# A change to a kernel

A Trainium2 kernel in raw Bass. Each change is traced through the code before it is run; then its result is given, and at the end why.

## The inputs

The reference program's inputs, by name, type and shape:

~~~text
x: float32 [8, 256, 128]
ctx_1024: float32 [8, 64, 128]
mask_SxS2_bk0: bool [256, 64]
L0_attn_Uq: float32 [8, 16, 32]
L0_attn_Vq: float32 [8, 32, 16]
L0_attn_bq: float32 [8, 16]
L0_attn_Uk: float32 [8, 16, 32]
L0_attn_Vk: float32 [8, 32, 16]
L0_attn_bk: float32 [8, 16]
L0_attn_Uv: float32 [8, 16, 32]
L0_attn_Vv: float32 [8, 32, 16]
L0_attn_bv: float32 [8, 16]
L0_xattn_Wq: float32 [128, 128]
L0_xattn_bq: float32 [128]
L0_xattn_Wk: float32 [128, 128]
L0_xattn_bk: float32 [128]
L0_xattn_Wv: float32 [128, 128]
L0_xattn_bv: float32 [128]
L0_xattn_Wo: float32 [128, 128]
L0_xattn_bo: float32 [128]
L0_ffn_router_w: float32 [8, 128]
L0_ffn_experts_bias: float32 [8]
L0_ffn_w1: float32 [8, 128, 256]
L0_ffn_w3: float32 [8, 128, 256]
L0_ffn_w2: float32 [8, 256, 128]
L0_ffn_sw1: float32 [1, 128, 256]
L0_ffn_sw3: float32 [1, 128, 256]
L0_ffn_sw2: float32 [1, 256, 128]
~~~

## The kernel

This version passes the check below. Parts that the changes do not touch are left out, as marked.

~~~python
from contextlib import ExitStack
import concourse.bass as bass
from concourse import mybir
from concourse.alu_op_type import AluOpType as ALU
F32 = mybir.dt.float32
BF16 = mybir.dt.bfloat16
U32 = mybir.dt.uint32
U8 = mybir.dt.uint8
ACT = mybir.ActivationFunctionType
AX_X = mybir.AxisListType.X
P = 128
B, S, D = 8, 256, 128
QT = S // P
NT = B * QT
H1, DH1, R1 = 8, 16, 32
H2, DH2, SK = 16, 8, 64
PAIRS = H2 // 2
E, HF = 8, 256
CH = HF // P
GT = 512
NG = B * S // GT
NE = E + 1
EPS = 1e-5
SCALE1 = 1.0 / DH1 ** 0.5
SCALE2 = 1.0 / DH2 ** 0.5
MASKED = -(2.0 ** 100)
TERMS = [3, 2, 1]
NTERM = sum(TERMS)
K1 = NTERM * DH1
M1 = K1
# ... lines 31 to 34 left out
SPLIT_STEPS = 3
LN_STEPS = 9
LN_STATS = 7
STAGES = 5
FIRST_FULL, LAST_FULL = STAGES, B - 1
N_STEPS = B + STAGES - 1
def pipeline(eng, step):
    def at(s):
        return [s - k if 0 <= s - k < B else None for k in range(STAGES)]
    for s in range(FIRST_FULL):
        step(at(s))
    with eng.Fori(FIRST_FULL, LAST_FULL + 1) as s:
        step([s - k for k in range(STAGES)])
    for s in range(LAST_FULL + 1, N_STEPS):
        step(at(s))
def on(b):
    return b is not None
def wait_alone(eng, sem, value, carrier):
    eng.wait_ge(sem, value)
    if not isinstance(value, int):
        eng.sem_inc(carrier, 1)
def decoder_kernel(nc, t):
    ctx = ExitStack()
    with ctx:
        def sb(name, shape, dt=F32):
            return ctx.enter_context(nc.sbuf_tensor(name, shape, dt))
        def pb(name, shape, dt=F32):
            return ctx.enter_context(nc.psum_tensor(name, shape, dt))
        def sem(name):
            return ctx.enter_context(nc.semaphore(name))
# ... lines 65 to 69 left out
        wqkv = sb("wqkv", [P, 3, P])
# ... lines 71 to 79 left out
        xTv = sb("xTv", [P, S])
        xT = sb("xT", [P, S])
# ... lines 82 to 91 left out
        qS = sb("qS", [K1M, 2, H1, S], BF16)
# ... lines 93 to 96 left out
        vaug = sb("vaug", [P, QT, H1, 32])
# ... lines 98 to 100 left out
        probs2 = sb("probs2", [P, 4, 2 * S])
# ... lines 102 to 110 left out
        mrow1 = sb("mrow1", [2 * H1, S], BF16)
        mrow2 = sb("mrow2", [2 * H2, S], BF16)
        o1s = sb("o1s", [P, 2, S])
# ... lines 114 to 154 left out
        ps_exp = [pb(f"ps_exp{i}", [P, 512]) for i in range(3)]
        ps_pv = pb("ps_pv", [P, 512])
        ps_in = pb("ps_in", [P, 512])
        ps_post = pb("ps_post", [P, 512])
        dram_qk = nc.dram_tensor("qk_parts", [B, 2, 3, P, S], BF16).ap()
        dram_q2 = nc.dram_tensor("q2_parts", [B, 3, P, S], BF16).ap()
        dram_k2 = nc.dram_tensor("k2_parts", [3, P, B * SK], BF16).ap()
        names = """loaded_low loaded_wx loaded_x loaded_xv loaded_res loaded_ffn
# ... lines 163 to 167 left out
            q2_ready q2_kept q2_split q2_out q2_stacked
            xmax_ready xmax_done m2_split m2T_ready m2T_kept m2_stacked
            xsc_ready xexp_done pv2_done o2_kept o2T_ready ln2 att2T_ready att2T_kept wo_ready rstd2
            x2T_ready x2T_kept
            lg_ready route gap_exp up_ready silu_done hid_done down_ready acc_done ln3 rstd3 stored carrier""".split()
        s = {n: sem(n) for n in names}
        block = ctx.enter_context(nc.Block())
        class Steps:
            def __init__(self, eng, name, base=0):
                self.eng, self.sem, self.base, self.k = eng, s[name], base, 0
            def inc(self, ins):
                ins.then_inc(self.sem, 1)
                self.k += 1
            def wait(self):
                wait_alone(self.eng, self.sem, self.base + self.k, s["carrier"])
            def then(self, ins):
                self.inc(ins)
                self.wait()
        def tiles_of(buf, b):
            return buf[:, bass.ds(b * QT, QT), :]
        def tokens_of(buf, b, n=S):
            return buf[:, bass.ds(b * n, n)]
        @block.sync
        def _(sp):
            def load(dst, src, name):
                sp.dma_start(dst, src).then_inc(s[name], 16)
            load(ident[:], t["ident"], "loaded_low")
            load(headmask[:], t["headmask"], "loaded_low")
            load(lowV[:], t["lowV"], "loaded_low")
            load(lowU[:], t["lowU"], "loaded_low")
            load(bqk[:], t["bqk"], "loaded_low")
            load(maskT[:], t["maskT"], "loaded_low")
            load(wx[:], t["wx"], "loaded_wx")
            load(bx[:], t["bx"], "loaded_wx")
            load(ctxT[:], t["ctxT"], "loaded_wx")
            load(xres[:], t["x"].rearrange("(n p) d -> p n d", p=P), "loaded_res")
            load(bvB[:], t["bv1"].partition_broadcast(P), "loaded_res")
            load(boB[:], t["bo"].partition_broadcast(P), "loaded_res")
            load(kS[M1:K1M, :, :, :].rearrange("p a h t -> p (a h t)").bitcast(F32), t["onesrow"][:, 0:H1 * S],
                 "rows_loaded")
            load(k2S[K2:K2M, :, :].rearrange("p h t -> p (h t)").bitcast(F32), t["onesrow"], "rows_loaded")
            def stack_q(rows, parts, dh, name):
                at = 0
                for a, n in enumerate(TERMS):
                    src = parts[a].rearrange("(d h) t -> d (h t)", d=dh)
                    load(rows(at * dh, n * dh), src.unsqueeze(0).to_broadcast([n, dh, src.shape[1]]), name)
                    at += n
            def stack_k(rows, parts, dh, name):
                at = 0
                for n in TERMS:
                    load(rows(at * dh, n * dh), parts[0:n].rearrange("a (d h) t -> (a d) (h t)", d=dh), name)
                    at += n
            def rows_of(buf, first=0):
                return lambda at, n: buf[first + at:first + at + n].rearrange("p h t -> p (h t)")
            load(xT[:], t["xT"][:, 0:S], "loaded_x")
            def step(b):
                b0, b1, b2, b3, b4 = b
                if on(b0):
                    if on(b1):
                        wait_alone(sp, s["v_ready"], b1 + 1, s["carrier"])
                    load(xTv[:], t["xT"][:, bass.ds(b0 * S, S)], "loaded_xv")
                if on(b3):
                    wait_alone(sp, s["q2_out"], 16 * (b3 + 1), s["carrier"])
                    if on(b4):
                        wait_alone(sp, s["xsc_ready"], 4 * (b4 + 1), s["carrier"])
                    stack_q(rows_of(q2S, C2), dram_q2[b3], DH2, "q2_stacked")
                if on(b0):
                    wait_alone(sp, s["qk_ready"], b0 + 1, s["carrier"])
                    load(xT[:], t["xT"][:, bass.ds((b0 + 1) % B * S, S)], "loaded_x")
                if on(b1):
                    wait_alone(sp, s["mT_kept"], b1 + 1, s["carrier"])
                    load(qS[M1:M1 + 2, b1 % 2, :, :].rearrange("p h t -> p (h t)"), mrow1[:], "m_stacked")
                if on(b0):
                    wait_alone(sp, s["qk_split"], SPLIT_STEPS * (b0 + 1), s["carrier"])
                    load(dram_qk[b0].rearrange("j a p t -> p (j a) t"),
                         qkparts[:].rearrange("p j a t -> p (j a) t"), "qk_out")
                if on(b0):
                    wait_alone(sp, s["qk_out"], 16 * (b0 + 1), s["carrier"])
                    if not isinstance(b0, int) or b0 >= 2:
                        wait_alone(sp, s["sc_ready"], H1 * (b0 - 1), s["carrier"])
                    stack_q(rows_of(qS[:, b0 % 2]), dram_qk[b0, 0], DH1, "qk_stacked")
                    stack_k(rows_of(kS[:, b0 % 2]), dram_qk[b0, 1], DH1, "qk_stacked")
                if on(b3):
                    wait_alone(sp, s["m2T_kept"], b3 + 1, s["carrier"])
                    load(q2S[K2:K2 + 2, :, :].rearrange("p h t -> p (h t)"), mrow2[:], "m2_stacked")
                if on(b2):
                    wait_alone(sp, s["q2_split"], SPLIT_STEPS * (b2 + 1), s["carrier"])
                    load(dram_q2[b2].rearrange("a p t -> p a t"), q2parts[:], "q2_out")
                if isinstance(b0, int) and b0 == 1:
                    sp.wait_ge(s["k2_split"], SPLIT_STEPS)
                    load(dram_k2.rearrange("a p t -> p a t"), k2parts, "k2_out")
                    sp.wait_ge(s["k2_out"], 16)
                    stack_k(rows_of(k2S, C2), dram_k2, DH2, "k2_stacked")
            pipeline(sp, step)
            outv = t["out"].rearrange("(n p) d -> p n d", p=P)
            for n in range(NT // 4):
                sp.wait_ge(s["ln3"], 4 + NT + 4 * (n + 1))
                load(outv[:, 4 * n:4 * n + 4, :], yout[:, 4 * n:4 * n + 4, :], "stored")
            sp.wait_ge(s["stored"], 16 * (NT // 4))
        @block.gpsimd
        def _(pool):
            g = nc.gpsimd
            g.memset(vaug[:], 0.0).then_inc(s["rows_set"], 1)
            g.memset(v2aug[:], 0.0).then_inc(s["rows_set"], 1)
            pool.wait_ge(s["rows_set"], 2)
            g.memset(vaug[:, :, :, DH1:DH1 + 1], 1.0).then_inc(s["rows_set"], 1)
            g.memset(neghalf[:], -0.5).then_inc(s["rows_set"], 1)
            g.memset(nh3[:], -0.5).then_inc(s["rows_set"], 1)
            g.memset(cw[:, :, E:NE], 1.0).then_inc(s["rows_set"], 1)
            def load_expert_weights(i):
                dst, routed, shared = ((w1, "w1", "sw1"), (w3, "w3", "sw3"), (w2, "w2", "sw2"))[i]
                pool.dma_start(dst[:, 0:E], t[routed]).then_inc(s["loaded_ffn"], 16)
                pool.dma_start(dst[:, E:NE], t[shared]).then_inc(s["loaded_ffn"], 16)
            def load_router():
                pool.dma_start(rwT[:], t["rwT"]).then_inc(s["loaded_ffn"], 16)
                pool.dma_start(ebB[:], t["ebias"].partition_broadcast(P)).then_inc(s["loaded_ffn"], 16)
                pool.dma_start(iotaE[:], t["iotaE"]).then_inc(s["loaded_ffn"], 16)
            def split(st, src, hi, mid, lo, rest):
                st.inc(g.tensor_tensor(mid, src, hi, ALU.subtract))
                st.then(g.tensor_tensor(rest, src, hi, ALU.subtract))
                st.then(g.tensor_tensor(lo, rest, mid, ALU.subtract))
            def split_k2():
                pool.wait_ge(s["k2_kept"], 2)
                split(Steps(pool, "k2_split"), k2_32, *(k2parts[:, a, :] for a in range(3)), k2rest)
            def add_value_bias():
                pool.wait_ge(s["loaded_res"], 48)
                g.tensor_tensor(xres[:], xres[:], bvB[:].unsqueeze(1).to_broadcast([P, NT, P]),
                                ALU.add).then_inc(s["res_set"], 1)
            def rstd(ln, name, b, mv, ve, rs):
                wait_alone(pool, s[ln], LN_STEPS * b + LN_STATS, s["carrier"])
                st = Steps(pool, name, 2 * b)
                st.then(g.tensor_scalar(ve[:], mv[:, :, 1], EPS, None, ALU.add))
                st.inc(g.tensor_tensor(rs[:], ve[:], neghalf[:], ALU.pow))
            def step(b):
                b0, b1, b2, b3, b4 = b
                if on(b0):
                    wait_alone(pool, s["qk_kept"], b0 + 1, s["carrier"])
                    wait_alone(pool, s["qk_out"], 16 * b0, s["carrier"])
                    split(Steps(pool, "qk_split", SPLIT_STEPS * b0), qk32[:].rearrange("p (j t) -> p j t", j=2),
                          *(qkparts[:, :, a, :] for a in range(3)), qkrest[:].rearrange("p (j t) -> p j t", j=2))
                    if isinstance(b0, int) and b0 == 0:
                        split_k2()
                        add_value_bias()
                    if isinstance(b0, int) and b0 in (1, 2, 3):
                        load_expert_weights(b0 - 1)
                        if b0 == 3:
                            load_router()
                if on(b2):
                    rstd("ln1", "rstd1", b2, mv1, ve1, rs1)
                if on(b4):
                    rstd("ln2", "rstd2", b4, mv2, ve2, rs2)
                if on(b2):
                    wait_alone(pool, s["ln1"], LN_STEPS * (b2 + 1), s["carrier"])
                    g.tensor_tensor(tiles_of(xres, b2), x1[:],
                                    boB[:].unsqueeze(1).to_broadcast([P, QT, P]), ALU.add).then_inc(s["res1"], 1)
                    wait_alone(pool, s["q2_kept"], 2 * (b2 + 1), s["carrier"])
                    wait_alone(pool, s["q2_out"], 16 * b2, s["carrier"])
                    split(Steps(pool, "q2_split", SPLIT_STEPS * b2), q2_32[:], *(q2parts[:, a, :] for a in range(3)),
                          q2rest[:])
                if on(b4):
                    wait_alone(pool, s["ln2"], LN_STEPS * (b4 + 1), s["carrier"])
                    g.tensor_copy(tiles_of(acc, b4), x2[:]).then_inc(s["acc_set"], 1)
            pipeline(pool, step)
# ... lines 331 to 335 left out
        def _(pe):
# ... lines 337 to 343 left out
            pe.wait_ge(s["w_kept"], 1)
            def context():
                pe.wait_ge(s["loaded_wx"], 48)
                mm(ps_post[:], wx[:, 1, :], ctxT[:], start=True, stop=True).then_inc(s["k2_ready"], 1)
                for b in range(B):
                    for a in range(2):
                        m = mm(ps_exp[b // 4][64 * a:64 * a + 64, (b % 4) * P:(b % 4 + 1) * P],
                               ctxT[:, b * SK:(b + 1) * SK], wx[:, 2, :], start=True, stop=True,
                               tile_position=(0, 64 * a))
                m.then_inc(s["v2_ready"], 1)
            def max_tile(b, i):
                if i >= 2:
                    pe.wait_ge(s["max_done"], H1 * b + i - 1)
                qt, hp = divmod(i, H1 // 2)
                for j in range(2):
                    h = 2 * hp + j
                    m = mm(ps_max[i % 2][:, j * S:(j + 1) * S], qS[0:K1, b % 2, h, qt * P:(qt + 1) * P],
                           kS[0:K1, b % 2, h, :], start=True, stop=True)
                m.then_inc(s["max_ready"], 1)
            def score_tile(b, h):
                if h >= 3:
                    pe.wait_ge(s["exp_done"], H1 * b + h - 2)
                for kt in range(QT):
                    m = mm(ps_exp[(4 + h) % 3][:, kt * S:(kt + 1) * S], kS[:, b % 2, h, kt * P:(kt + 1) * P],
                           qS[:, b % 2, h, :], start=True, stop=True)
                m.then_inc(s["sc_ready"], 1)
            def pv_group(b, g):
                pe.wait_ge(s["exp_done"], H1 * b + 4 * g + 4)
                for kt in range(QT):
                    for j in range(4):
                        h = 4 * g + j
                        m = mm(ps_pv[32 * j:32 * j + 32, g * S:(g + 1) * S], vaug[:, kt, h, :],
                               probs1[:, h, kt * S:(kt + 1) * S], start=kt == 0, stop=kt == QT - 1,
                               tile_position=(0, 32 * j))
                m.then_inc(s["pv1_done"], 1)
            def xscore_tile(b, i):
                if i == 0:
                    pe.wait_ge(s["k2cur_set"], b + 1)
                if i == 3:
                    pe.wait_ge(s["xexp_done"], 4 * b + 1)
                for pr in range(2):
                    for a in range(2):
                        h = 4 * i + 2 * pr + a
                        m = mm(ps_exp[i % 3][64 * a:64 * a + 64, pr * S:(pr + 1) * S],
                               k2cur[:, h, :], q2S[:, h, :], start=True, stop=True,
                               tile_position=(0, 64 * a))
                m.then_inc(s["xsc_ready"], 1)
            def xpv_group(b, g):
                pe.wait_ge(s["v2cur_set"], b + 1)
                pe.wait_ge(s["xexp_done"], 4 * b + 2 * g + 2)
                for j in range(4):
                    pr = 4 * g + j
                    m = mm(ps_pv[32 * j:32 * j + 32, g * S:(g + 1) * S], v2cur[:, pr, :],
                           probs2[:, pr // 2, (pr % 2) * S:(pr % 2 + 1) * S], start=True, stop=True,
                           tile_position=(0, 32 * j))
                m.then_inc(s["pv2_done"], 1)
            def xmax_tile(b, i):
                if i >= 2:
                    pe.wait_ge(s["xmax_done"], 4 * b + i - 1)
                qt, hh = divmod(i, 2)
                for j in range(8):
                    h = 8 * hh + j
                    m = mm(ps_max[(i + 1) % 2][:, j * SK:(j + 1) * SK], q2S[0:K2, h, qt * P:(qt + 1) * P],
                           k2S[0:K2, h, bass.ds(b * SK, SK)], start=True, stop=True)
                m.then_inc(s["xmax_ready"], 1)
            def transpose_heads(b, src, name):
                for qt in range(QT):
                    for g in range(2):
                        c = (qt * 2 + g) * P
                        m = tr(ps_post[:, c:c + P], src[:, g, qt * P:(qt + 1) * P], ident[:])
                m.then_inc(s[name], 1)
            def transpose_tiles(src, name):
                for qt in range(QT):
                    m = tr(ps_post[:, qt * P:(qt + 1) * P], src(qt), ident[:])
                m.then_inc(s[name], 1)
            def transpose_max(mneg, n, name):
                for qt in range(QT):
                    m = tr(ps_max[0].bitcast(BF16)[0:n, qt * P:(qt + 1) * P], mneg[:, qt, :], identb[:])
                m.then_inc(s[name], 1)
            def step(b):
                b0, b1, b2, b3, b4 = b
                if on(b1):
                    pe.wait_ge(s["qk_kept"], b1 + 1)
                    pe.wait_ge(s["loaded_xv"], 16 * (b1 + 1))
                    for qt in range(QT):
                        m = mm(ps_in[:, qt * P:(qt + 1) * P], xTv[:, qt * P:(qt + 1) * P], wqkv[:, 2, :],
                               start=True, stop=True)
                    m.then_inc(s["v_ready"], 1)
                if on(b1):
                    pe.wait_ge(s["qk_stacked"], 16 * 6 * (b1 + 1))
                    if on(b3) and (not isinstance(b3, int) or b3 >= 1):
                        pe.wait_ge(s["m2T_kept"], b3)
                    max_tile(b1, 0)
                    max_tile(b1, 1)
                if on(b2):
                    pe.wait_ge(s["o1_kept"], b2 + 1)
                    if not isinstance(b2, int) or b2 >= 1:
                        pe.wait_ge(s["q2_kept"], 2 * b2)
                    if on(b4):
                        pe.wait_ge(s["x2T_kept"], b4)
                    transpose_heads(b2, o1s, "o1T_ready")
                if on(b4):
                    pe.wait_ge(s["m2_stacked"], 16 * (b4 + 1))
                for i in range(3):
                    if on(b4):
                        xscore_tile(b4, i)
                    if on(b1):
                        max_tile(b1, i + 2)
                if on(b4):
                    xscore_tile(b4, 3)
                if on(b0):
                    if on(b1):
                        pe.wait_ge(s["v_kept"], b1 + 1)
                    pe.wait_ge(s["loaded_x"], 16 * (b0 + 1))
                    for i in range(2):
                        m = mm(ps_in[:, i * S:(i + 1) * S], wqkv[:, i, :], xT[:], start=True, stop=True)
                    m.then_inc(s["qk_ready"], 1)
                    if isinstance(b0, int) and b0 == 0:
                        context()
                if on(b4):
                    xpv_group(b4, 0)
                if on(b1):
                    max_tile(b1, 5)
                if on(b4):
                    xpv_group(b4, 1)
                if on(b1):
                    max_tile(b1, 6)
                    max_tile(b1, 7)
                if on(b4):
                    pe.wait_ge(s["o2_kept"], b4 + 1)
                    if on(b2):
                        pe.wait_ge(s["ln1"], LN_STEPS * b2 + 2)
                    else:
                        pe.wait_ge(s["x2T_kept"], b4)
                    transpose_heads(b4, o2s, "o2T_ready")
                if on(b1):
                    pe.wait_ge(s["m_split"], 2 * (b1 + 1))
                    transpose_max(mneg1, 2 * H1, "mT_ready")
                if on(b3):
                    pe.wait_ge(s["q2_stacked"], 16 * 3 * (b3 + 1))
                    if isinstance(b3, int) and b3 == 0:
                        pe.wait_ge(s["mask_set"], 2)
                        pe.wait_ge(s["k2_stacked"], 16 * 3)
                        pe.wait_ge(s["rows_loaded"], 32)
                    xmax_tile(b3, 0)
                if on(b4):
                    pe.wait_ge(s["ln2"], LN_STEPS * b4 + 2)
                    transpose_tiles(lambda qt: att2[:, qt * H2:(qt + 1) * H2, :].rearrange("p h d -> p (h d)"),
                                    "att2T_ready")
                if on(b3):
                    if on(b1):
                        pe.wait_ge(s["mT_kept"], b1 + 1)
                    xmax_tile(b3, 1)
                if on(b4):
                    pe.wait_ge(s["att2T_kept"], b4 + 1)
                    for qt in range(QT):
                        m = mm(ps_post[:, S + qt * P:S + (qt + 1) * P], att2T[:, qt * P:(qt + 1) * P], wx[:, 3, :],
                               start=True, stop=True)
                    m.then_inc(s["wo_ready"], 1)
                if on(b3):
                    xmax_tile(b3, 2)
                    xmax_tile(b3, 3)
                if on(b1):
                    pe.wait_ge(s["m_stacked"], 16 * (b1 + 1))
                    if isinstance(b1, int) and b1 == 0:
                        pe.wait_ge(s["rows_loaded"], 32)
                        pe.wait_ge(s["v2_kept"], 4)
                    score_tile(b1, 0)
                    score_tile(b1, 1)
                    score_tile(b1, 2)
                if on(b2):
                    if on(b4):
                        pe.wait_ge(s["ln2"], LN_STEPS * b4 + 3)
                    pe.wait_ge(s["ln1"], LN_STEPS * (b2 + 1))
                    transpose_tiles(lambda qt: x1[:, qt, :], "x1T_ready")
                if on(b1):
                    score_tile(b1, 3)
                    score_tile(b1, 4)
                if on(b2):
                    pe.wait_ge(s["x1T_kept"], b2 + 1)
                    mm(ps_post[:, S:2 * S], wx[:, 0, :], x1Ts[:], start=True, stop=True).then_inc(s["q2_ready"], 1)
                if on(b1):
                    score_tile(b1, 5)
                    pe.wait_ge(s["v_kept"], b1 + 1)
                    if isinstance(b1, int) and b1 == 0:
                        pe.wait_ge(s["rows_set"], 3)
                    if on(b4):
                        pe.wait_ge(s["o2_kept"], b4 + 1)
                    pv_group(b1, 0)
                if on(b3):
                    pe.wait_ge(s["m2_split"], 2 * (b3 + 1))
                    transpose_max(mneg2, 2 * H2, "m2T_ready")
                if on(b1):
                    score_tile(b1, 6)
                    score_tile(b1, 7)
                if on(b4):
                    if on(b2):
                        pe.wait_ge(s["q2_kept"], 2 * (b2 + 1))
                    pe.wait_ge(s["ln2"], LN_STEPS * (b4 + 1))
                    transpose_tiles(lambda qt: x2[:, qt, :], "x2T_ready")
                if on(b1):
                    pv_group(b1, 1)
            pipeline(pe, step)
            pe.wait_ge(s["x2T_kept"], B)
            pe.wait_ge(s["loaded_ffn"], 16 * 9)
            for n in range(NT):
                m = mm(ps_in[:, n * E:(n + 1) * E], x2T[:, n * P:(n + 1) * P], rwT[:], start=True, stop=True)
            m.then_inc(s["lg_ready"], 1)
            up = [(ps_exp[0], ps_exp[1]), (ps_exp[2], ps_pv)]
            down = [ps_max[0], ps_max[1]]
            def up_unit(g, u):
                gate, lin = up[u % 2]
                if not (isinstance(g, int) and u < 2):
                    pe.wait_ge(s["hid_done"], g * NE * CH + u - 1)
                e, c = divmod(u, CH)
                x = x2T[:, bass.ds(g * GT, GT)]
                mm(gate[:], w1[:, e, c * P:(c + 1) * P], x, start=True, stop=True)
                mm(lin[:], w3[:, e, c * P:(c + 1) * P], x, start=True, stop=True).then_inc(s["up_ready"], 1)
            def down_unit(g, e):
                n = g * NE + e
                pe.wait_ge(s["hid_done"], (n + 1) * CH)
                if not (isinstance(g, int) and e < 2):
                    pe.wait_ge(s["acc_done"], n - 1)
                for q in range(GT // P):
                    for c in range(CH):
                        m = mm(down[e % 2][:, q * P:(q + 1) * P], hid[:, (e % 2) * CH + c, q * P:(q + 1) * P],
                               w2[:, e, c, :], start=c == 0, stop=c == CH - 1)
                m.then_inc(s["down_ready"], 1)
            def group(g):
                for e in range(NE):
                    for c in range(CH):
                        up_unit(g, e * CH + c)
                    if e >= 1:
                        down_unit(g, e - 1)
                down_unit(g, NE - 1)
# ... lines 579 to 582 left out
        def _(act):
            a = nc.scalar.activation
            def copy(out, in_, name, bias=None):
                if bias is None:
                    a(out, in_, ACT.Copy).then_inc(s[name], 1)
                else:
                    a(out, in_, ACT.Identity, bias=bias).then_inc(s[name], 1)
            act.wait_ge(s["w_ready"], 1)
            copy(wqkv[:].rearrange("p i d -> p (i d)"), ps_in[:, 0:3 * P], "w_kept")
            def exp1(b, h):
                act.wait_ge(s["sc_ready"], H1 * b + h + 1)
                a(probs1[:, h, :], ps_exp[(4 + h) % 3][:], ACT.Exp, scale=SCALE1).then_inc(s["exp_done"], 1)
            def step(b):
                b0, b1, b2, b3, b4 = b
                if on(b4):
                    for i in range(4):
                        act.wait_ge(s["xsc_ready"], 4 * b4 + i + 1)
                        a(probs2[:, i, :], ps_exp[i % 3][:], ACT.Exp, scale=SCALE2).then_inc(s["xexp_done"], 1)
                if on(b0):
                    act.wait_ge(s["qk_ready"], b0 + 1)
                    act.wait_ge(s["qk_split"], SPLIT_STEPS * b0)
                    act.wait_ge(s["qk_out"], 16 * b0)
                    for j in range(2):
                        a(qk32[:, j * S:(j + 1) * S], ps_in[:, j * S:(j + 1) * S], ACT.Identity, bias=bqk[:, j:j + 1])
                        m = a(qkparts[:, j, 0, :], ps_in[:, j * S:(j + 1) * S], ACT.Identity, bias=bqk[:, j:j + 1])
                    m.then_inc(s["qk_kept"], 1)
                    if isinstance(b0, int) and b0 == 0:
                        act.wait_ge(s["k2_ready"], 1)
                        copy(k2_32, ps_post[:], "k2_kept", bx[:, 1:2])
                        copy(k2parts[:, 0, :], ps_post[:], "k2_kept", bx[:, 1:2])
                if on(b4):
                    act.wait_ge(s["pv2_done"], 2 * (b4 + 1))
                    copy(o2s[:].rearrange("p g q -> p (g q)"), ps_pv[:], "o2_kept")
                if on(b1):
                    act.wait_ge(s["mT_ready"], b1 + 1)
                    act.wait_ge(s["m_stacked"], 16 * b1)
                    copy(mrow1[:], ps_max[0].bitcast(BF16)[0:2 * H1, 0:S], "mT_kept")
                if on(b4):
                    act.wait_ge(s["att2T_ready"], b4 + 1)
                    copy(att2T[:], ps_post[:, 0:S], "att2T_kept", bx[:, 2:3])
                if on(b1):
                    if isinstance(b1, int) and b1 == 0:
                        act.wait_ge(s["k2_out"], 16)
                    for h in range(3):
                        exp1(b1, h)
                if on(b2):
                    act.wait_ge(s["x1T_ready"], b2 + 1)
                    copy(x1Ts[:], ps_post[:, 0:S], "x1T_kept")
                if on(b1):
                    exp1(b1, 3)
                    exp1(b1, 4)
                if on(b2):
                    act.wait_ge(s["q2_ready"], b2 + 1)
                    act.wait_ge(s["q2_split"], SPLIT_STEPS * b2)
                    act.wait_ge(s["q2_out"], 16 * b2)
                    copy(q2_32[:], ps_post[:, S:2 * S], "q2_kept", bx[:, 0:1])
                    copy(q2parts[:, 0, :], ps_post[:, S:2 * S], "q2_kept", bx[:, 0:1])
                if on(b1):
                    exp1(b1, 5)
                if on(b3):
                    act.wait_ge(s["m2T_ready"], b3 + 1)
                    act.wait_ge(s["m2_stacked"], 16 * b3)
                    copy(mrow2[:], ps_max[0].bitcast(BF16)[0:2 * H2, 0:S], "m2T_kept")
                if on(b1):
                    exp1(b1, 6)
                    exp1(b1, 7)
                if on(b4):
                    act.wait_ge(s["x2T_ready"], b4 + 1)
                    copy(tokens_of(x2T, b4), ps_post[:, 0:S], "x2T_kept")
                if on(b1):
                    act.wait_ge(s["pv1_done"], 2 * (b1 + 1))
                    copy(o1s[:].rearrange("p g q -> p (g q)"), ps_pv[:], "o1_kept")
            pipeline(act, step)
            act.wait_ge(s["route"], 2 * NT + 2)
            a(rw[:, :, 1], gap[:], ACT.Exp).then_inc(s["gap_exp"], 1)
            gates = [ps_exp[0], ps_exp[2]]
            def silus(g):
                for u in range(NE * CH):
                    act.wait_ge(s["up_ready"], g * NE * CH + u + 1)
                    if not (isinstance(g, int) and u < 2):
                        act.wait_ge(s["hid_done"], g * NE * CH + u - 1)
                    a(silu[:, u % 2, :], gates[u % 2][:], ACT.Silu).then_inc(s["silu_done"], 1)
            silus(0)
            with act.Fori(1, NG) as g:
                silus(g)
        @block.vector
        def _(dve):
            v = nc.vector
            dve.wait_ge(s["loaded_low"], 96)
            for i in range(3):
                for c in range(2):
                    mask = headmask[:, c, :].unsqueeze(2).to_broadcast([P, H1, DH1])
                    for dst, src in ((bdV, lowV), (bdU, lowU)):
                        order = "p (d h) -> p h d" if dst is bdU and i < 2 else "p (h d) -> p h d"
                        v.tensor_tensor(dst[:, i, c, :].rearrange(order, h=H1),
                                        src[:, i, c, :].unsqueeze(1).to_broadcast([P, H1, DH1]), mask,
                                        ALU.mult).then_inc(s["bd_built"], 1)
            v.tensor_copy(identb[:], ident[:]).then_inc(s["consts_set"], 1)
# ... lines 681 to 690 left out
            for half in range(2):
                for a in range(2):
                    src = ps_exp[half][64 * a:64 * a + 64, :].rearrange("p (n a d) -> p n a d", a=2, d=DH2)
                    dst = v2aug[64 * a:64 * a + 64, 4 * half:4 * half + 4, :, 16 * a:16 * a + DH2]
                    v.tensor_copy(dst.rearrange("p b r d -> p (b r) d"), src[:, :, a, :]).then_inc(s["v2_kept"], 1)
            def max_tile(b, i):
                dve.wait_ge(s["max_ready"], H1 * b + i + 1)
                qt, hp = divmod(i, H1 // 2)
                v.tensor_reduce(mx1[:, qt, 2 * hp:2 * hp + 2], ps_max[i % 2][:].rearrange("p (h k) -> p h k", h=2),
                                AX_X, ALU.max).then_inc(s["max_done"], 1)
            def split_max(name, b, mx, mneg, n):
                st = Steps(dve, name, 2 * b)
                st.then(v.tensor_scalar(mneg[:, :, 0:n], mx[:], -1.0, None, ALU.mult))
                st.inc(v.scalar_tensor_tensor(mneg[:, :, n:2 * n], mx[:], -1.0, mneg[:, :, 0:n],
                                              ALU.mult, ALU.subtract))
            def normalise(st, rsum, att, d, w):
                pv = ps_post[:].rearrange("p (n w) -> p n w", w=w)
                n = rsum.shape[1]
                st.then(v.reciprocal(rsum[:], pv[:, :, d]))
                st.then(v.tensor_tensor(att[:], pv[:, :, 0:d], rsum[:].unsqueeze(2).to_broadcast([P, n, d]), ALU.mult))
            def xmax_tile(b, i):
                dve.wait_ge(s["xmax_ready"], 4 * b + i + 1)
                qt, hh = divmod(i, 2)
                v.tensor_reduce(mx2[:, qt, 8 * hh:8 * hh + 8],
                                ps_max[(i + 1) % 2][:].rearrange("p (h k) -> p h k", h=8),
                                AX_X, ALU.max).then_inc(s["xmax_done"], 1)
            def statistics(st, y, stt, mv):
                for qt in range(QT):
                    st.inc(v.bn_stats(stt[:, qt, :], y[:, qt, :]))
                st.wait()
                for qt in range(QT):
                    st.inc(v.bn_aggr(mv[:, qt, :], stt[:, qt, :]))
            def apply_norm(st, x, b, y, mv, rs):
                for qt in range(QT):
                    st.inc(v.tensor_scalar(x[:, qt, :], y[:, qt, :], mv[:, qt, 0:1], rs[:, qt:qt + 1],
                                           ALU.subtract, ALU.mult))
            def step(b):
                b0, b1, b2, b3, b4 = b
                if on(b1):
                    max_tile(b1, 0)
                    dve.wait_ge(s["v_ready"], b1 + 1)
                    v.tensor_copy(vaug[:, :, :, 0:DH1].rearrange("p q h d -> p (q h) d"),
                                  ps_in[:, 0:S].rearrange("p (n d) -> p n d", d=DH1)).then_inc(s["v_kept"], 1)
                    max_tile(b1, 1)
                if on(b2):
                    ln1 = Steps(dve, "ln1", LN_STEPS * b2)
                    dve.wait_ge(s["o1T_ready"], b2 + 1)
                    normalise(ln1, rsum1, att1, DH1, 32)
                if on(b1):
                    for i in range(2, 8):
                        max_tile(b1, i)
                    dve.wait_ge(s["max_done"], H1 * (b1 + 1))
                    split_max("m_split", b1, mx1, mneg1, H1)
                if on(b4):
                    ln2 = Steps(dve, "ln2", LN_STEPS * b4)
                    dve.wait_ge(s["o2T_ready"], b4 + 1)
                    normalise(ln2, rsum2, att2, DH2, 16)
                if on(b3):
                    xmax_tile(b3, 0)
                if on(b2):
                    if isinstance(b2, int) and b2 == 0:
                        dve.wait_ge(s["res_set"], 1)
                    ln1.then(v.tensor_tensor(y1[:], att1[:].rearrange("p (q h) d -> p q (h d)", q=QT),
                                             tiles_of(xres, b2), ALU.add))
                    statistics(ln1, y1, st1, mv1)
                if on(b3):
                    xmax_tile(b3, 1)
                if on(b4):
                    dve.wait_ge(s["wo_ready"], b4 + 1)
                    dve.wait_ge(s["res1"], b4 + 1)
                    ln2.then(v.tensor_tensor(y2[:], ps_post[:, S:2 * S].rearrange("p (q d) -> p q d", q=QT),
                                             tiles_of(xres, b4), ALU.add))
                if on(b3):
                    xmax_tile(b3, 2)
                if on(b2):
                    dve.wait_ge(s["rstd1"], 2 * (b2 + 1))
                    apply_norm(ln1, x1, b2, y1, mv1, rs1)
                if on(b3):
                    xmax_tile(b3, 3)
                if on(b4):
                    statistics(ln2, y2, st2, mv2)
                if on(b3):
                    dve.wait_ge(s["xmax_done"], 4 * (b3 + 1))
                    split_max("m2_split", b3, mx2, mneg2, H2)
                if on(b4):
                    dve.wait_ge(s["rstd2"], 2 * (b4 + 1))
                    apply_norm(ln2, x2, b4, y2, mv2, rs2)
                if on(b3):
                    if on(b4):
                        dve.wait_ge(s["pv2_done"], 2 * (b4 + 1))
                    else:
                        dve.wait_ge(s["v2_kept"], 4)
                        dve.wait_ge(s["ones_set"], 2)
                    v.tensor_copy(k2cur[:], k2S[:, :, bass.ds(b3 * SK, SK)]).then_inc(s["k2cur_set"], 1)
                    v.tensor_copy(v2cur[:], v2aug[:, b3, :, :]).then_inc(s["v2cur_set"], 1)
            pipeline(dve, step)
            dve.wait_ge(s["lg_ready"], 1)
            r = Steps(dve, "route")
            r.then(v.tensor_tensor(logits[:], ps_in[:, 0:NT * E].rearrange("p (n e) -> p n e", e=E),
                                   ebB[:].unsqueeze(1).to_broadcast([P, NT, E]), ALU.add))
            for n in range(NT):
# ... lines 792 to 809 left out
            def accumulate(g, e):
                dve.wait_ge(s["down_ready"], g * NE + e + 1)
                if not (isinstance(g, int) and e == 0):
                    dve.wait_ge(s["acc_done"], g * NE + e)
                for q in range(GT // P):
                    n = g * (GT // P) + q
                    m = v.scalar_tensor_tensor(acc[:, n, :], down[e % 2][:, q * P:(q + 1) * P], cw[:, n, e:e + 1],
                                               acc[:, n, :], ALU.mult, ALU.add)
                m.then_inc(s["acc_done"], 1)
            def products(g):
                for e in range(NE):
                    if not (isinstance(g, int) and e < 2):
                        dve.wait_ge(s["down_ready"], g * NE + e - 1)
                    for c in range(CH):
                        dve.wait_ge(s["silu_done"], (g * NE + e) * CH + c + 1)
                        v.tensor_tensor(hid[:, (e % 2) * CH + c, :], silu[:, c, :], lins[c][:], ALU.mult)\
                            .then_inc(s["hid_done"], 1)
                    if e >= 1:
                        accumulate(g, e - 1)
                accumulate(g, NE - 1)
# ... lines 830 to 846 left out
def kernel(**inputs):
# ... lines 848 to 853 left out
    def rows(w):
        return w.reshape(2, P, DH1).transpose(1, 0, 2)
# ... lines 856 to 883 left out
    a["iotaE"] = np.tile(np.arange(E, dtype=f), (P, 1))
    nc = bacc.Bacc("TRN2", target_bir_lowering=False, num_devices=1)
    t = {n: nc.dram_tensor("in_" + n, v.shape, mybir.dt.from_np(v.dtype), kind="ExternalInput").ap()
         for n, v in a.items()}
    t["out"] = nc.dram_tensor("out", [B * S, D], F32, kind="ExternalOutput").ap()
# ... lines 889 to 892 left out
~~~

## The check

Each version is built for the chip and then run in the instruction-level simulator with its race detector on. The run must end, and the outputs must be finite and agree with the reference within bounds. A version can fail by a data race, a semaphore race, a deadlock, NaN or inf, wrong values, a read of memory that it has not written, or a refusal by the build. The simulator fills memory that was never written with NaN and refuses most reads of bytes that still belong to an earlier tile.

## Change 1, to the kernel above

~~~diff
--- before.py
+++ after.py
@@ -222,10 +222,6 @@
             load(xT[:], t["xT"][:, 0:S], "loaded_x")
             def step(b):
                 b0, b1, b2, b3, b4 = b
-                if on(b0):
-                    if on(b1):
-                        wait_alone(sp, s["v_ready"], b1 + 1, s["carrier"])
-                    load(xTv[:], t["xT"][:, bass.ds(b0 * S, S)], "loaded_xv")
                 if on(b3):
                     wait_alone(sp, s["q2_out"], 16 * (b3 + 1), s["carrier"])
                     if on(b4):
@@ -234,19 +230,23 @@
                 if on(b0):
                     wait_alone(sp, s["qk_ready"], b0 + 1, s["carrier"])
                     load(xT[:], t["xT"][:, bass.ds((b0 + 1) % B * S, S)], "loaded_x")
-                if on(b1):
-                    wait_alone(sp, s["mT_kept"], b1 + 1, s["carrier"])
-                    load(qS[M1:M1 + 2, b1 % 2, :, :].rearrange("p h t -> p (h t)"), mrow1[:], "m_stacked")
                 if on(b0):
                     wait_alone(sp, s["qk_split"], SPLIT_STEPS * (b0 + 1), s["carrier"])
                     load(dram_qk[b0].rearrange("j a p t -> p (j a) t"),
                          qkparts[:].rearrange("p j a t -> p (j a) t"), "qk_out")
+                if on(b1):
+                    wait_alone(sp, s["mT_kept"], b1 + 1, s["carrier"])
+                    load(qS[M1:M1 + 2, b1 % 2, :, :].rearrange("p h t -> p (h t)"), mrow1[:], "m_stacked")
                 if on(b0):
                     wait_alone(sp, s["qk_out"], 16 * (b0 + 1), s["carrier"])
                     if not isinstance(b0, int) or b0 >= 2:
                         wait_alone(sp, s["sc_ready"], H1 * (b0 - 1), s["carrier"])
                     stack_q(rows_of(qS[:, b0 % 2]), dram_qk[b0, 0], DH1, "qk_stacked")
                     stack_k(rows_of(kS[:, b0 % 2]), dram_qk[b0, 1], DH1, "qk_stacked")
+                if on(b0):
+                    if on(b1):
+                        wait_alone(sp, s["v_ready"], b1 + 1, s["carrier"])
+                    load(xTv[:], t["xT"][:, bass.ds(b0 * S, S)], "loaded_xv")
                 if on(b3):
                     wait_alone(sp, s["m2T_kept"], b3 + 1, s["carrier"])
                     load(q2S[K2:K2 + 2, :, :].rearrange("p h t -> p (h t)"), mrow2[:], "m2_stacked")
@@ -422,19 +422,32 @@
                 m.then_inc(s[name], 1)
             def step(b):
                 b0, b1, b2, b3, b4 = b
-                if on(b1):
-                    pe.wait_ge(s["qk_kept"], b1 + 1)
-                    pe.wait_ge(s["loaded_xv"], 16 * (b1 + 1))
-                    for qt in range(QT):
-                        m = mm(ps_in[:, qt * P:(qt + 1) * P], xTv[:, qt * P:(qt + 1) * P], wqkv[:, 2, :],
-                               start=True, stop=True)
-                    m.then_inc(s["v_ready"], 1)
+                if on(b0):
+                    if on(b1) and (not isinstance(b1, int) or b1 >= 1):
+                        pe.wait_ge(s["v_kept"], b1)
+                    elif on(b1):
+                        pe.wait_ge(s["qk_kept"], 1)
+                    pe.wait_ge(s["loaded_x"], 16 * (b0 + 1))
+                    for i in range(2):
+                        m = mm(ps_in[:, i * S:(i + 1) * S], wqkv[:, i, :], xT[:], start=True, stop=True)
+                    m.then_inc(s["qk_ready"], 1)
+                    if isinstance(b0, int) and b0 == 0:
+                        context()
                 if on(b1):
                     pe.wait_ge(s["qk_stacked"], 16 * 6 * (b1 + 1))
                     if on(b3) and (not isinstance(b3, int) or b3 >= 1):
                         pe.wait_ge(s["m2T_kept"], b3)
                     max_tile(b1, 0)
                     max_tile(b1, 1)
+                if on(b2):
+                    pv_group(b2, 1)
+                if on(b4):
+                    pe.wait_ge(s["m2_stacked"], 16 * (b4 + 1))
+                for i in range(2):
+                    if on(b4):
+                        xscore_tile(b4, i)
+                    if on(b1):
+                        max_tile(b1, i + 2)
                 if on(b2):
                     pe.wait_ge(s["o1_kept"], b2 + 1)
                     if not isinstance(b2, int) or b2 >= 1:
@@ -443,32 +456,28 @@
                         pe.wait_ge(s["x2T_kept"], b4)
                     transpose_heads(b2, o1s, "o1T_ready")
                 if on(b4):
-                    pe.wait_ge(s["m2_stacked"], 16 * (b4 + 1))
-                for i in range(3):
-                    if on(b4):
-                        xscore_tile(b4, i)
-                    if on(b1):
-                        max_tile(b1, i + 2)
+                    xscore_tile(b4, 2)
+                if on(b1):
+                    max_tile(b1, 4)
                 if on(b4):
                     xscore_tile(b4, 3)
-                if on(b0):
-                    if on(b1):
-                        pe.wait_ge(s["v_kept"], b1 + 1)
-                    pe.wait_ge(s["loaded_x"], 16 * (b0 + 1))
-                    for i in range(2):
-                        m = mm(ps_in[:, i * S:(i + 1) * S], wqkv[:, i, :], xT[:], start=True, stop=True)
-                    m.then_inc(s["qk_ready"], 1)
-                    if isinstance(b0, int) and b0 == 0:
-                        context()
+                if on(b1):
+                    max_tile(b1, 5)
                 if on(b4):
                     xpv_group(b4, 0)
                 if on(b1):
-                    max_tile(b1, 5)
+                    max_tile(b1, 6)
                 if on(b4):
                     xpv_group(b4, 1)
                 if on(b1):
-                    max_tile(b1, 6)
                     max_tile(b1, 7)
+                    if on(b0):
+                        pe.wait_ge(s["qk_kept"], b0 + 1)
+                    pe.wait_ge(s["loaded_xv"], 16 * (b1 + 1))
+                    for qt in range(QT):
+                        m = mm(ps_in[:, qt * P:(qt + 1) * P], xTv[:, qt * P:(qt + 1) * P], wqkv[:, 2, :],
+                               start=True, stop=True)
+                    m.then_inc(s["v_ready"], 1)
                 if on(b4):
                     pe.wait_ge(s["o2_kept"], b4 + 1)
                     if on(b2):
@@ -500,9 +509,6 @@
                         m = mm(ps_post[:, S + qt * P:S + (qt + 1) * P], att2T[:, qt * P:(qt + 1) * P], wx[:, 3, :],
                                start=True, stop=True)
                     m.then_inc(s["wo_ready"], 1)
-                if on(b3):
-                    xmax_tile(b3, 2)
-                    xmax_tile(b3, 3)
                 if on(b1):
                     pe.wait_ge(s["m_stacked"], 16 * (b1 + 1))
                     if isinstance(b1, int) and b1 == 0:
@@ -511,6 +517,8 @@
                     score_tile(b1, 0)
                     score_tile(b1, 1)
                     score_tile(b1, 2)
+                if on(b3):
+                    xmax_tile(b3, 2)
                 if on(b2):
                     if on(b4):
                         pe.wait_ge(s["ln2"], LN_STEPS * b4 + 3)
@@ -518,6 +526,9 @@
                     transpose_tiles(lambda qt: x1[:, qt, :], "x1T_ready")
                 if on(b1):
                     score_tile(b1, 3)
+                if on(b3):
+                    xmax_tile(b3, 3)
+                if on(b1):
                     score_tile(b1, 4)
                 if on(b2):
                     pe.wait_ge(s["x1T_kept"], b2 + 1)
@@ -541,8 +552,6 @@
                         pe.wait_ge(s["q2_kept"], 2 * (b2 + 1))
                     pe.wait_ge(s["ln2"], LN_STEPS * (b4 + 1))
                     transpose_tiles(lambda qt: x2[:, qt, :], "x2T_ready")
-                if on(b1):
-                    pv_group(b1, 1)
             pipeline(pe, step)
             pe.wait_ge(s["x2T_kept"], B)
             pe.wait_ge(s["loaded_ffn"], 16 * 9)
@@ -594,10 +603,6 @@
                 a(probs1[:, h, :], ps_exp[(4 + h) % 3][:], ACT.Exp, scale=SCALE1).then_inc(s["exp_done"], 1)
             def step(b):
                 b0, b1, b2, b3, b4 = b
-                if on(b4):
-                    for i in range(4):
-                        act.wait_ge(s["xsc_ready"], 4 * b4 + i + 1)
-                        a(probs2[:, i, :], ps_exp[i % 3][:], ACT.Exp, scale=SCALE2).then_inc(s["xexp_done"], 1)
                 if on(b0):
                     act.wait_ge(s["qk_ready"], b0 + 1)
                     act.wait_ge(s["qk_split"], SPLIT_STEPS * b0)
@@ -610,6 +615,13 @@
                         act.wait_ge(s["k2_ready"], 1)
                         copy(k2_32, ps_post[:], "k2_kept", bx[:, 1:2])
                         copy(k2parts[:, 0, :], ps_post[:], "k2_kept", bx[:, 1:2])
+                if on(b2):
+                    act.wait_ge(s["pv1_done"], 2 * (b2 + 1))
+                    copy(o1s[:].rearrange("p g q -> p (g q)"), ps_pv[:], "o1_kept")
+                if on(b4):
+                    for i in range(4):
+                        act.wait_ge(s["xsc_ready"], 4 * b4 + i + 1)
+                        a(probs2[:, i, :], ps_exp[i % 3][:], ACT.Exp, scale=SCALE2).then_inc(s["xexp_done"], 1)
                 if on(b4):
                     act.wait_ge(s["pv2_done"], 2 * (b4 + 1))
                     copy(o2s[:].rearrange("p g q -> p (g q)"), ps_pv[:], "o2_kept")
@@ -649,9 +661,6 @@
                 if on(b4):
                     act.wait_ge(s["x2T_ready"], b4 + 1)
                     copy(tokens_of(x2T, b4), ps_post[:, 0:S], "x2T_kept")
-                if on(b1):
-                    act.wait_ge(s["pv1_done"], 2 * (b1 + 1))
-                    copy(o1s[:].rearrange("p g q -> p (g q)"), ps_pv[:], "o1_kept")
             pipeline(act, step)
             act.wait_ge(s["route"], 2 * NT + 2)
             a(rw[:, :, 1], gap[:], ACT.Exp).then_inc(s["gap_exp"], 1)
@@ -727,20 +736,22 @@
             def step(b):
                 b0, b1, b2, b3, b4 = b
                 if on(b1):
-                    max_tile(b1, 0)
-                    dve.wait_ge(s["v_ready"], b1 + 1)
-                    v.tensor_copy(vaug[:, :, :, 0:DH1].rearrange("p q h d -> p (q h) d"),
-                                  ps_in[:, 0:S].rearrange("p (n d) -> p n d", d=DH1)).then_inc(s["v_kept"], 1)
-                    max_tile(b1, 1)
+                    for i in range(4):
+                        max_tile(b1, i)
                 if on(b2):
                     ln1 = Steps(dve, "ln1", LN_STEPS * b2)
                     dve.wait_ge(s["o1T_ready"], b2 + 1)
                     normalise(ln1, rsum1, att1, DH1, 32)
                 if on(b1):
-                    for i in range(2, 8):
+                    for i in range(4, 8):
                         max_tile(b1, i)
                     dve.wait_ge(s["max_done"], H1 * (b1 + 1))
                     split_max("m_split", b1, mx1, mneg1, H1)
+                    dve.wait_ge(s["v_ready"], b1 + 1)
+                    if on(b2):
+                        dve.wait_ge(s["pv1_done"], 2 * (b2 + 1))
+                    v.tensor_copy(vaug[:, :, :, 0:DH1].rearrange("p q h d -> p (q h) d"),
+                                  ps_in[:, 0:S].rearrange("p (n d) -> p n d", d=DH1)).then_inc(s["v_kept"], 1)
                 if on(b4):
                     ln2 = Steps(dve, "ln2", LN_STEPS * b4)
                     dve.wait_ge(s["o2T_ready"], b4 + 1)
~~~

### Trace

1. The diff, hunk by hunk.
- SP: the `xTv` load (`v_ready` wait) moves below the stacking loads; the `m_stacked` load (`mT_kept` wait) moves below the `qk_out` store.
- PE, top of step: QK projection of b0 into `ps_in` moves first, with waits `v_kept` b1 or `qk_kept` 1. V of b1 leaves the top. `pv_group(b2, 1)` enters after two max tiles. The o1 transpose moves below xscore 1 and max 3.
- PE, middle: V of b1 follows max 7 with wait `qk_kept` b0+1; `xmax_tile` 2 and 3 move among the score tiles.
- PE, end: `pv_group(b1, 1)` leaves.
- ACT: the `ps_pv` to `o1s` copy moves from the end of step (b1) to after the QK copies (b2), ahead of the cross exps.
- DVE: max tiles 0..3 run before `normalise`; the V copy into `vaug` follows `split_max` and gains `pv1_done` 2*(b2+1).
No shapes, buffers or names are new.

2. `ps_in`, early steps. Step 0: QK(0) is written after `w_kept`. Step 1 (b0=1, b1=0): the `elif` waits `qk_kept` 1, so ACT has read QK(0). V(0) then waits `qk_kept` 2, so QK(1) has been read. DVE copies after `v_ready` 1. Step 2 (b1=1): QK(2) waits `v_kept` 1, which is the V(0) copy. A loop trip s=5 has b1=4: `v_kept` 4 covers V(3), and `qk_kept` 6 covers QK(5). The half-bank and full-bank uses never meet.

3. `ps_in`, tail. Step 8 has b0 None and b1=7, so V(7) writes with neither `qk_kept` nor `v_kept` beside it. Can DVE still be reading V(6)? In step 7 the PE executes `pe.wait_ge(s["v_kept"], b1 + 1)` with value 7 ahead of `pv_group(6, 0)`. QK(7) was covered by `qk_kept` 8 before V(6). Both hazards are closed by waits one step earlier on the same queue.

4. `vaug` has one slot. `pv_group(b2, 1)` now reads it in the step in which DVE writes V(b1). DVE waits `pv1_done` 2*(b2+1). The increments come as g0(b2), g1(b2), g0(b1), and g0(b1) itself waits `v_kept` b1+1, so g0(b1) cannot supply the value early. For b1=7 in step 8, b2=6: value 14, both groups of 6. In step 1 there is no earlier reader. The Pool memset of `vaug` precedes the Pool split that feeds `qk_split`, `qk_out`, `qk_stacked` and `max_ready`, so the step-1 V copy follows it; the later `memset` of 1.0 touches column 16, outside 0:DH1, and the PE waits `rows_set` 3.

5. `probs1` heads 4..7 are read by the delayed group while ACT will write b1's exps. ACT's `act.wait_ge(s["pv1_done"], 2 * (b2 + 1))` stands earlier in ACT's step than `exp1(b1, 0)`. Heads 4..7 are safe.

6. `ps_pv` now holds half 0 across the step edge. Between `pv_group(b,0)` and `pv_group(b,1)` the PE issues score tiles 6 and 7, m2T, x2T, QK and two max tiles, none to that bank. The second group's start flag clears bits only after group 0's accumulation is over; the Trainium skill page on PSUM says data stays. The next writer, `xpv_group(b4, 0)`, follows `pe.wait_ge(s["o1_kept"], b2 + 1)`, and `pv_group(b1, 0)` follows it too, plus `o2_kept` b4+1. In step 10 b2 is None: `o1_kept` 8 and `o2_kept` 6 were awaited in step 9. `o1s` itself is rewritten only after `pv1_done`, issued on PE after the previous o1 transpose; the PSUM-side page of the Trainium skill states that matmuls complete in program order.

7. `ps_exp`. The removed end-of-step group carried wait `exp_done` 8*b+8, which freed all three banks for xscore. Is it lost? `pv_group(b2, 1)` repeats it before `xscore_tile(b4, 0)`: step 4 waits 24, covering b=2. In steps 10 and 11 b2 is None, but the last scores (b=7) were covered by 64 in step 9. Score tiles 0..2 on steps 2 and 3, without b4, have the same wait: step 2 waits 8. With b4, `xpv_group` waits `xexp_done` up to 4*b4+4. The banks are free.

8. `ps_max`. xmax 0,1,2,3 use slots 1,0,1,0. mT is in slot 0 and `mT_kept` precedes xmax 1. xmax 2 waits `xmax_done` 4*b3+1, xmax 3 waits 4*b3+2; score tiles do not touch these banks. m2T waits `m2_split`, after all four reductions. Next step's `max_tile(b1,0)` waits `m2T_kept` b3, with b3 already one larger, so it means the step just ended. Without b3, `m_stacked` implies `mT_kept`.

9. Cycle question, DVE against PE. DVE takes max 0..3, then `o1T_ready`. PE issues max 3 before the o1 transpose, whose `o1_kept` comes from ACT after QK copies and `pv1_done`; neither needs DVE's later work. PE's max 4 and 5 need counts 3 and 4, available; max 6 needs 5, after `normalise`. Then `split_max`, then `v_ready`: V follows max 7 and needs `qk_kept` only. o2T then needs `ln1` 9*b2+2, already reached.

10. Cycle question, the delayed xmax. DVE order is xmax 2, `apply_norm` ln1, xmax 3. PE order is scores 0..2, xmax 2, x1T (waits full `ln1`), score 3, xmax 3. x1T needs xmax 2 but not xmax 3. Pool runs rstd1 before rstd2, and rstd2's statistics follow xmax 3. Score 3 needs exp 0, which ACT does before x1T. No loop is formed.

11. Cycle question, SP. `mT_kept` now stands behind `qk_split` of b0, and PE scores wait `m_stacked`. Pool's split is first in its step and needs `qk_kept` and `qk_out` 16*b0; ACT gives `qk_kept` right after QK, first on PE. `v_ready` on SP precedes only `m2T_kept` and later items; V is issued before any of them. `loaded_xv` 16*(b1+1) was issued in the preceding step. In step 1, `k2_out` follows `mT_kept` 1 and `v_ready` 1; ACT needs `k2_out` only after `mT_kept`. `sc_ready` 8*(b0-1) counts scores of earlier steps.

12. DMA hazards. `xTv` reload waits `v_ready` b1+1; `xT` reload waits `qk_ready`. `m_stacked` writes rows M1..M1+1 of slot b1%2, while the stacking loads write slot b0%2. These are disjoint. The aliases behind `k2parts` and `k2_32` are in lines left out; the ACT waits on `k2_out` and `qk_split` stay, and the first `o1s` write is now later.

13. `ps_post`: o1T keeps `q2_kept` 2*b2 and `x2T_kept` b4; the o2T, att2T and x1T waits are unaltered. In the FFN tail, `x2T_kept` 8, waits on `o2_kept`, and the step-8 `v_kept` 8 cover reuse of `ps_pv` and `ps_in`.

14. Nothing found fails. The riskiest new access is `pv_group(b2, 1)` reading `vaug` while V(b1) is pending, closed by `dve.wait_ge(s["pv1_done"], 2 * (b2 + 1))`. Residual doubt lies in unseen aliases and in register use of the new loop waits. A pass is expected.

Verdict before the run: it passes the check (chance of passing: 84 in 100).

### Result

The version passed the check.

## Why change 1 passed

A near version failed with a data race:

~~~text
PsumBankConflict: PSUM bank conflict (core 0): PE WRITE(ps_in) and the earlier Activation READ(ps_in) both use PSUM bank 6, partitions 0-31, and nothing orders them: the earlier instruction is Activation instruction #5 and engine PE is only synchronized with Activation instructions through #1.
Prior Instruction I-2420 : ACT Activation out=[dt.bfloat16@qkparts_set+768:[[1536, 128], [1, 256]]] in=[dt.float32@ps_in_set+256:[[512, 128], [1, 256]], dt.float32@bqk_set+1:[[2, 128], [1, 1]], 1, 0] func=ActivationFunctionType.Identity  update:S[qk_kept]++1
[cut]
~~~

From that version to this one:

~~~diff
--- before.py
+++ after.py
@@ -426,4 +426,6 @@
                     if on(b1) and (not isinstance(b1, int) or b1 >= 1):
                         pe.wait_ge(s["v_kept"], b1)
+                    elif on(b1):
+                        pe.wait_ge(s["qk_kept"], 1)
                     pe.wait_ge(s["loaded_x"], 16 * (b0 + 1))
                     for i in range(2):
~~~

The tightest place is step 1 of the pipeline (b0=1, b1=0), where the change puts the QK projection first on PE. QK(1) overwrites `ps_in` while ACT may still be reading QK(0) from it. The other printed waits ahead of it cannot help: `w_kept` 1 covers ACT's weight copy, `loaded_x` 16 and `loaded_wx` 48 count input loads, and `loaded_x` 32 follows a load that SP issues after `qk_ready` 1, which says nothing about ACT's reads.

The line that orders the pair is `elif on(b1): pe.wait_ge(s["qk_kept"], 1)`. The near version lacks exactly those two lines. Its message names PE's write of `ps_in` and ACT's read at `ps_in_set+256`, the j=1 `qkparts` copy that increments `qk_kept`. That is ACT instruction 5: the `w_kept` copy, then four activations. PE is synchronized only through 1, the weight copy.

For b1 >= 1 the wait is `v_kept` b1. It also covers the older ACT reads, because V(b1-1) was issued after PE's `qk_kept` wait of the step before. Before the change, V at the top of the step waited `qk_kept` b1+1, and QK then waited `v_kept` b1+1.

The rule, that two engines on one PSUM bank and quadrant must be ordered, is in the message and in the Trainium skill's PSUM page.

On a chip. No chip run of this version is shown, and a pass in the simulator leaves that open.

The trace in hindsight. Step 2 decided it: it takes step 1 by hand and names the `elif` wait on `qk_kept` 1 as what covers QK(0). Step 9 is false in one phrase: V does not need `qk_kept` only, because it also waits `loaded_xv` 16*(b1+1), which step 11 covers. Step 14 calls the `vaug` read the riskiest access; the near run points instead at the `ps_in` reuse that step 2 had closed. Step 8 does not name what covers `xmax_tile(b3, 1)` in step 9, where b1 is None: `m2_stacked` 96 (b4=5) implies `m2T_kept` 6. Step 12 left the aliases of `k2parts` and `k2_32` to lines left out, and step 14 left register use open; for the build and the simulator the pass settles both.

To carry over. When a projection into a shared PSUM bank moves ahead of the matmul whose wait protected it, check the first trip by hand: the general wait may be skipped there, and the projection must then be ordered after the reader of the previous contents in another way, here by PE's wait on `qk_kept`.
